# A change to a kernel

A Trainium2 kernel in raw Bass. Each change is traced through the code before it is run; then its result is given, and at the end why.

## The inputs

The reference program's inputs, by name, type and shape:

~~~text
x: float32 [50000, 160]
src: int32 [25000]
dst: int32 [25000]
edge_attr_10: float32 [25000, 10]
edge_attr_16: float32 [25000, 16]
edge_attr_4: float32 [25000, 4]
edge_attr_8: float32 [25000, 8]
node_vec1: float32 [50000, 1]
node_vec1_n2: float32 [50000, 1]
node_vec1_n3: float32 [50000, 1]
L0_gnn_W_sc_s: float32 [64, 64]
L0_gnn_W_sc_v: float32 [32, 32]
L0_gnn_W1_s: float32 [64, 64]
L0_gnn_W1_v: float32 [32, 32]
L0_gnn_W2_s: float32 [96, 64]
L0_gnn_W2_v: float32 [96, 32]
L0_gnn_W3: float32 [96, 1]
L0_gnn_fcW1: float32 [8, 64]
L0_gnn_fcW2: float32 [64, 192]
L1_gnn_W_si0: float32 [64, 64]
L1_gnn_W_si1: float32 [32, 32]
L1_gnn_W_l1_0: float32 [64, 64]
L1_gnn_W_l1_1: float32 [32, 32]
L1_gnn_W_l2_00: float32 [64, 64]
L1_gnn_W_l2_10: float32 [32, 64]
L1_gnn_W_l2_01: float32 [64, 32]
L1_gnn_W_l2_11: float32 [32, 32]
L1_gnn_W_fc1: float32 [10, 100]
L1_gnn_W_fc2: float32 [100, 192]
L2_gnn_Wfc1: float32 [16, 64]
L2_gnn_Wfc2: float32 [64, 192]
L2_gnn_Wsc0: float32 [64, 64]
L2_gnn_Wsc1: float32 [32, 32]
L2_gnn_Wl1_0: float32 [64, 64]
L2_gnn_Wl1_1: float32 [32, 32]
L2_gnn_Wl2_s: float32 [96, 64]
L2_gnn_Wl2_v: float32 [96, 32]
L2_gnn_Wa: float32 [96, 1]
L3_gnn_Ws_sc_a: float32 [64, 64]
L3_gnn_Wv_sc_a: float32 [32, 32]
L3_gnn_Ws_sc_c: float32 [64, 64]
L3_gnn_Wv_sc_c: float32 [32, 32]
L3_gnn_Ws_l1_a: float32 [64, 64]
L3_gnn_Wv_l1_a: float32 [32, 32]
L3_gnn_Ws_l1_c: float32 [64, 64]
L3_gnn_Wv_l1_c: float32 [32, 32]
L3_gnn_W_fc1: float32 [10, 100]
L3_gnn_W_fc2: float32 [100, 192]
L3_gnn_Ws_l2_a: float32 [96, 96]
L3_gnn_Wv_l2_a: float32 [96, 96]
L3_gnn_Ws_l2_c: float32 [96, 96]
L3_gnn_Wv_l2_c: float32 [96, 96]
L3_gnn_Ws_l3: float32 [96, 64]
L3_gnn_Wv_l3: float32 [96, 32]
~~~

## The kernel

This version passes the check below. Parts that the changes do not touch are left out, as marked.

~~~python
import numpy as np
import concourse.bass as bass
from concourse import mybir
from contextlib import ExitStack
N_NODES, N_EDGES = 50000, 25000
S, V = 64, 32
F = S + 3 * V
XW = F + 4
CH = 128
P = 128
BT = 4
NBLK = 100
NP = NBLK * BT * P
NPAIR = 98
NT = 2 * NPAIR
EP = NT * P
EA = 38
RING = 8
TRING = 4
SQRT_LAG = [2, 2, 2, 3]
APPLY_LAG = [4, 3, 3, 4]
STORE_LAG = [5, 4, 4, 5]
A_LEAD = [5, 2, 2, 2]
QUAD = 4
NRING = 8
X_EARLY = 4
OUT_LAG = 7
XGR = 4
AW = 2 + F
AW3 = 2 * F
MW = 24
MF = 96
MC = 4 * MF
# ... lines 34 to 36 left out
XC = 4 + 2 * F + 4 + 2 * 30
EA_AT = 2 * F + 8
W1C = 2 * F
SCC = BT * F + S
FAR = 262144.0
R3 = float(1.0 / np.sqrt(3.0))
C_S, C_X = float(np.sin(np.pi / 8.0)), float(np.cos(np.pi / 8.0))
EPS = 1e-5
SORT_COLS = 784
ZN, ZRUNS = 2592, 25
Z_FIRST, Z_OPEN, Z_PER_PAIR = 9, 4, 3
TWO_PI_HI = 6.28125
TWO_PI_LO = float(2 * np.pi - 6.28125)
GUESS = float(0x5f3759df)
ROUND = 12582912.0
r = lambda n: float(1.0 / np.sqrt(float(n)))
LAYERS = [
# ... lines 54 to 62 left out
NAMES = [
# ... lines 64 to 74 left out
PACKED = [L["hid"] == 64 for L in LAYERS]
FC1C = [P if PACKED[l] else 2 * P for l in range(4)]
FC2C = [384 if PACKED[l] else 192 for l in range(4)]
WAT, WCOLS = [], 0
for l, L in enumerate(LAYERS):
    at = {}
    for key, width in (('fc1', FC1C[l]), ('fc2', FC2C[l]), ('w1', W1C * L["groups"])):
        at[key] = WCOLS
# ... lines 83 to 85 left out
SC_ALL = sum(SCC * m["groups"] for m in LAYERS)
L2_AT, W2_AT, SMALL = 0, 480, 480 + 3 * W2C
V_BLOCKS = [(0, MF, 0, 32), (1, 0, 32, MF), (2, 64, 0, 64), (3, 0, 64, MF), (4, 32, 0, MF)]
# ... lines 89 to 93 left out
        n, at, G = NAMES[l], WAT[l], L["groups"]
# ... lines 95 to 128 left out
def back(k, turn, lag, ring=RING):
    return (k - lag) % ring, turn + (k - lag) // ring
def steps(eng, first, last, steady, body, ring=RING):
    lo, hi = steady
    for q in range(first, lo):
        body(q, q % ring, q // ring)
    with eng.Fori(0, (hi - lo) // ring) as i:
        for k in range(ring):
            body(i * ring + (lo + k), k, i + lo // ring)
    for q in range(hi, last):
        body(q, q % ring, q // ring)
def within(q, lo, hi):
    return lo <= q < hi if isinstance(q, int) else True
def wait(eng, sem, value):
    if isinstance(value, int) and value <= 0:
        return
    eng.wait_ge(sem, value)
def alone(eng, passed):
    eng.sem_inc(passed, 1)
def build(nc, nodes, front, back_rows, gate_rows, pairs, first4, eattr, main, small, self_rows, mark_rows, out):
    f32, i32, bf16 = mybir.dt.float32, mybir.dt.int32, mybir.dt.bfloat16
    ALU, ACT, AX = mybir.AluOpType, mybir.ActivationFunctionType, mybir.AxisListType
    ctx = ExitStack()
    with ctx:
        def sb(name, shape, dt=f32):
            return ctx.enter_context(nc.sbuf_tensor(name, shape, dt))
        def sem(name):
            return ctx.enter_context(nc.semaphore(name))
        def sems(name, n):
            return [sem(f"{name}{i}") for i in range(n)]
        xtab = [nodes] + [nc.dram_tensor(f"x_after_{l}", (NP, F), f32, kind="Internal").ap() for l in range(3)]
        agg = nc.dram_tensor("aggregates", (NP, AW), f32, kind="Internal").ap()
        rec_pairs = nc.dram_tensor("sorted_pairs", (EP, 2), i32, kind="Internal").ap()
        rec_attr = nc.dram_tensor("sorted_attr", (EP, EA), f32, kind="Internal").ap()
        rec_first4 = nc.dram_tensor("sorted_first4", (EP, 4), f32, kind="Internal").ap()
        flag_row = nc.dram_tensor("run_flags", (1, EP), bf16, kind="Internal").ap()
        dst_row0 = nc.dram_tensor("given_dst", (1, EP), f32, kind="Internal").ap()
        wide = sb("wide", [P, EP])
        flags_all = wide[:, 0:EP // 2].bitcast(bf16)
        meta_all = sb("meta_all", [P, NPAIR, MW])
        dst_index = sb("dst_index", [P, NPAIR, 2], i32)
        index_ring = sb("index_ring", [P, XGR, 2], i32)
        mark_ring = sb("mark_ring", [P, XGR, 2, 4])
        dst_marks = sb("dst_marks", [P, NPAIR, 2, 4])
        dst_count = sb("dst_count", [P, NPAIR, 2])
        ident = sb("ident", [P, P])
        ones = sb("ones", [P, 1])
# ... lines 176 to 178 left out
        gate_all = sb("gate_all", [P, NBLK * BT * 3])
# ... lines 180 to 185 left out
        meta = sb("meta", [P, RING, MW])
        xg = sb("xg", [P, XGR, XC])
# ... lines 188 to 192 left out
        arena = sb("arena", [P, NRING * BT * (F + AW)])
# ... lines 194 to 198 left out
        tot = arena[:, o4:o4 + TRING * 2 * (2 + AW3)].rearrange("p (r t c) -> p r t c", r=TRING, t=2)
# ... lines 200 to 206 left out
        attr = sb("attr", [P, NRING, BT, 3])
# ... lines 208 to 213 left out
        gates = sb("gates", [P, NRING, BT, 2])
# ... lines 215 to 217 left out
        def part(a, n, rows=NPAIR):
            return arena[0:rows, a:a + n]
# ... lines 220 to 230 left out
        dst1 = part(3028, 256)
# ... lines 232 to 237 left out
        later1 = part(7020, 256)
# ... lines 239 to 246 left out
        sort_attr = arena[:, 6952:6952 + EA]
        attr_rows = wide[0:NPAIR, EP // 2:EP // 2 + 256 * 4]
        blank = arena[:, 7424:7424 + ZN]
        raw = nT[:, :, :].rearrange("p b c -> p (b c)")[:, 0:SMALL]
        count_last, count_whole, count_past = (part(6720 + NPAIR * n, NPAIR, 1) for n in range(3))
        L2_STRIP = P + 3 * MF
        l2_rows = arena[:, 5364:5364 + 2 * L2_STRIP]
        two_banks = [ctx.enter_context(nc.psum_tensor(f"bank{i}", [P, 1024], f32)) for i in range(4)]
        bank = [two_banks[i // 2][:, (i % 2) * 512:(i % 2) * 512 + 512] for i in range(8)]
        passed_any = sem("passed")
        passed = {e: passed_any for e in ("sp", "gp", "pe", "dve", "act")}
# ... lines 258 to 275 left out
        CHAIN_FLAGS = 9
        counts_ready, counts_turned = sem("counts_ready"), sem("counts_turned")
        blank_ready = sem("blank_ready")
        zeroed = sems("zeroed", Z_OPEN)
        marks_kept = sem("marks_kept")
        marks_in, index_ready, count_chain, dst_ready = sems("marks_in", XGR), sem("index_ready"), sem("count_chain"), sem("dst_ready")
        extra_gated, tot_summed = sem("extra_gated"), sem("tot_summed")
        meta_in, ea_in = sems("meta_in", RING), sems("ea_in", XGR)
        gathered, spread = sems("gathered", RING), sems("spread", RING)
        turned, turned_out = sem("turned"), sem("turned_out")
        h_ready, h_act, f_ready, w_ready = sem("h_ready"), sem("h_act"), sem("f_ready"), sem("w_ready")
        y_ready, wy_ready, dprod_ready, msg_ready = sem("y_ready"), sem("wy_ready"), sem("dprod_ready"), sem("msg_ready")
        fa_out, f_summed, f_free = sem("fa_out"), sem("f_summed"), sem("f_free")
        msg_turned, scanned = sem("msg_turned"), sem("scanned")
        tot_ready, tot_out = sems("tot_ready", 2), sems("tot_out", 2)
        half_done = sem("half_done")
        TRIG_OPS, ROOT_OPS = 7, 12
        x_in, a_in, stored = sems("x_in", NRING), sems("a_in", NRING), sems("stored", NRING)
        nturned, nturned_out, sc_ready = sem("nturned"), sem("nturned_out"), sem("sc_ready")
        abs_ready, first_added, attr_copied = sem("abs_ready"), sem("first_added"), sem("attr_copied")
# ... lines 296 to 303 left out
        slot_uses = [len(range(k, NPAIR, RING)) for k in range(RING)]
        EDGE_STEADY = (RING, 96)
        FIRST_STEADY = (2 * RING, 96)
        NODE_STEADY = (NRING, 96)
        LOADS_STEADY = (NRING, 88)
        def edge_count(l, q):
            return q + (l * NPAIR + 1)
        def slot_count(l, k, turn):
            return turn + (l * slot_uses[k] + 1)
        def given_count(l, k, turn):
            return turn * (RING // XGR) + (k // XGR + l * len(range(k % XGR, NPAIR, XGR)) + 1)
        def node_count(l, b):
            return b + (l * NBLK + 1)
        node_uses = [len(range(k, NBLK, NRING)) for k in range(NRING)]
        def node_slot(l, k, turn):
            return turn + (l * node_uses[k] + 1)
        def bank_of(G, k, j):
            if G == 2:
                return bank[4 + j], 0
            return (bank[4 + 2 * (k % 2)], j * F) if j < 3 else (bank[5 + 2 * (k % 2)], 0)
# ... lines 324 to 327 left out
        def _(sp):
# ... lines 329 to 341 left out
            def bring_flags(c, landed):
                sp.dma_start(flags_all[:, c * piece:(c + 1) * piece], flag_row[:, c * piece:(c + 1) * piece].to_broadcast([P, piece]))\
                    .then_inc(landed, 16)
            bring_flags(0, flags_in_first)
            for l in range(4):
                L = LAYERS[l]
                def edge_loads(q, k, turn):
                    if within(q, 0, NPAIR):
                        pair = q if isinstance(q, int) else sp.snap(q)
                        ea = rec_attr.rearrange("(q t p) c -> p q t c", t=2, p=P)
                        if l or within(q, RING, NPAIR):
                            wait(sp, spread[k], slot_count(l, k, turn - 1) * 32)
                        alone(sp, passed["sp"])
                        sp.dma_start(meta[:, k, :], meta_all[:, bass.ds(pair, 1), :]
                                     .rearrange("p o c -> p (o c)")).then_inc(meta_in[k], 16)
                        wait(sp, turned, edge_count(l, q - XGR))
                        alone(sp, passed["sp"])
                        sp.dma_start(xg[:, k % XGR, EA_AT:XC].rearrange("p (t c) -> p t c", t=2)[:, :, 0:L["rad"]],
# ... lines 360 to 377 left out
                def row_load(b, k):
                    at = b if isinstance(b, int) else sp.snap(b)
                    sp.dma_start(xn[:, place(k)], xrows[bass.ds(at, 1)].rearrange("o p c -> (o p) c")).then_inc(x_in[k], 16)
                for k in range(NRING if l else 0):
                    sp.wait_ge(stored[k], 16 * l * node_uses[k])
                if l == 0:
                    for n in range(Z_OPEN):
                        sp.wait_ge(zeroed[n], 16 * len(range(n, ZRUNS, Z_OPEN)))
                for k in range(X_EARLY):
                    row_load(k, k)
                for k in range(RING):
                    sp.wait_ge(spread[k], 32 * slot_uses[k] * (l + 1))
                def aggregate_load(b, k):
                    at = b if isinstance(b, int) else sp.snap(b)
                    if l in (0, 3):
                        wait(sp, x_added, b + ({0: 1, 3: NBLK + 1}[l] - NRING) if not isinstance(b, int) or b >= NRING else 0)
                    elif not isinstance(b, int) or b >= NRING:
                        wait(sp, sc_ready, 2 * (b + (l * NBLK + 1 - NRING)))
                    alone(sp, passed["sp"])
                    sp.dma_start(an[:, k].rearrange("p t c -> p (t c)"),
                                 arows[bass.ds(at, 1)].rearrange("o p c -> (o p) c")).then_inc(a_in[k], 16)
                def node_loads(b, k, turn):
                    if isinstance(b, int) and b == 0:
# ... lines 401 to 422 left out
        def _(gp):
# ... lines 424 to 454 left out
            gp.engine_nop().then_inc(records_ready, 1)
            gp.wait_ge(meta_ready, 1)
            for l in range(4):
                def edge_moves(q, k, turn):
                    if within(q, 0, NPAIR):
                        gp.wait_ge(meta_in[k], slot_count(l, k, turn) * 16)
                        wait(gp, turned, edge_count(l, q - XGR))
                        if l == 0:
                            wait(gp, y_ready, edge_count(l, q - XGR))
                        alone(gp, passed["gp"])
                        for t in range(2):
                            at = bass.IndirectOffsetOnAxis(ap=meta[:, k, t:t + 1].bitcast(i32), axis=0)
                            if l == 0:
                                gp.indirect_dma_start(xg[:, k % XGR, t * XW:(t + 1) * XW], None, (front, back_rows)[t], at).then_inc(gathered[k], 16)
                            else:
                                gp.indirect_dma_start(xg[:, k % XGR, 4 + t * F:4 + (t + 1) * F], None, xtab[l], at).then_inc(gathered[k], 16)
                    if within(q, 6, NPAIR + 6):
                        kk, tt = back(k, turn, 6)
                        if l == 0 and isinstance(q, int) and q == 6:
                            for n in range(Z_OPEN):
                                gp.wait_ge(zeroed[n], 16 * len(range(n, ZRUNS, Z_OPEN)))
                        if l < 3:
                            gp.wait_ge(tot_out[1], edge_count(l, q - 6))
                        else:
                            gp.wait_ge(tot_summed, q - 5)
                        alone(gp, passed["gp"])
                        for t in range(2):
                            at = bass.IndirectOffsetOnAxis(ap=meta[:, kk, 2 + t:3 + t].bitcast(i32), axis=0)
                            gp.indirect_dma_start(agg, at, tot[:, kk % TRING, t, 0:AW], None,
                                                  bounds_check=NP - 1, oob_is_err=False).then_inc(spread[kk], 16)
                for k in range(NRING):
                    wait(gp, stored[k], l * node_uses[k] * 16)
                steps(gp, 0, NPAIR + 6, EDGE_STEADY, edge_moves)
                if l == 0:
                    gp.wait_ge(gates_in, 16)
                def bring_gates(b, k):
                    at = b * (BT * 3)
                    if not isinstance(b, int):
                        at = gp.snap(at)
                    wait(gp, y_sum, node_count(l, b + 1 - NRING))
                    alone(gp, passed["gp"])
                    gp.tensor_copy(attr[:, k:k + 2].rearrange("p r t c -> p (r t c)"), gate_all[:, bass.ds(at, 2 * BT * 3)])\
                        .then_inc(attr_copied, 2)
# ... lines 498 to 532 left out
                def make_gates(b, k):
                    four = slice(k, k + QUAD)
                    wait(gp, y_sum, b + (QUAD - NRING))
                    gp.wait_ge(sin_ready, b + QUAD)
                    alone(gp, passed["gp"])
                    for n in range(2):
                        last = gp.tensor_tensor(gates[:, four, :, n], waves[:, four, n], attr[:, four, :, 0], ALU.mult)
                    last.then_inc(gates_ready, QUAD)
                def bring_marks(q, k, turn):
                    slot, use = k % XGR, turn * 2 + k // XGR
                    if within(q, XGR, NPAIR + XGR):
                        before = q - XGR if isinstance(q, int) else gp.snap(q - XGR)
                        gp.wait_ge(marks_in[slot], use * 32)
                        alone(gp, passed["gp"])
                        gp.tensor_copy(dst_marks[:, bass.ds(before, 1), :, :].rearrange("p o t c -> p (o t c)"),
                                       mark_ring[:, slot, :, :].rearrange("p t c -> p (t c)")).then_inc(marks_kept, 1)
                    if within(q, 0, NPAIR):
                        pair = q if isinstance(q, int) else gp.snap(q)
                        gp.tensor_copy(index_ring[:, slot, :], dst_index[:, bass.ds(pair, 1), :].rearrange("p o t -> p (o t)")).then_inc(index_ready, 1)
                        gp.wait_ge(index_ready, q + 1)
                        alone(gp, passed["gp"])
                        for t in range(2):
                            at = bass.IndirectOffsetOnAxis(ap=index_ring[:, slot, t:t + 1], axis=0)
                            gp.indirect_dma_start(mark_ring[:, slot, t, :], None, mark_rows, at).then_inc(marks_in[slot], 16)
                def gate_and_add(b, k, turn):
                    part = k % QUAD
                    ahead = QUAD - part
                    coming = (b + ahead, (k + ahead) % NRING, turn + (k + ahead) // NRING)
                    def angle_steps(*which):
                        if within(b, 0, NBLK - QUAD):
                            for n in which:
                                angle_step(n, *coming)
                    if part == 0:
                        if isinstance(b, int) and b == 0:
                            for n in range(7):
                                angle_step(n, b, k, turn)
                        make_gates(b, k)
                    angle_steps(*((), (0,), (3,), (6,))[part])
                    gp.wait_ge(gates_ready, b + 1)
                    gp.wait_ge(a_in[k], node_slot(l, k, turn) * 16)
                    alone(gp, passed["gp"])
                    row = an[:, k, :, 2:AW]
                    x = xn[:, place(k)].rearrange("p (t c) -> p t c", t=BT)
                    gp.tensor_tensor(row, row, gates[:, k, :, 0:1].to_broadcast([P, BT, F]), ALU.mult).then_inc(gated, 1)
                    angle_steps(*((), (1,), (4,), ())[part])
                    gp.wait_ge(gated, b + 1)
                    gp.wait_ge(nturned, node_count(l, b))
                    alone(gp, passed["gp"])
                    gp.tensor_tensor(x, x, row, ALU.add).then_inc(x_added, 1)
                    angle_steps(*((), (2,), (5,), ())[part])
                def add_both(b, k, turn):
                    kk, tt = back(k, turn, 1, NRING)
                    if within(b, 0, NBLK):
                        gp.wait_ge(a_in[k], node_slot(l, k, turn) * 16)
                        gp.wait_ge(nturned, node_count(l, b))
                        alone(gp, passed["gp"])
                        x = xn[:, place(k)].rearrange("p (t c) -> p t c", t=BT)
                        gp.tensor_tensor(x, x, an[:, k, :, 2:AW], ALU.add).then_inc(x_added, 1)
                    if within(b, 1, NBLK + 1):
                        gp.wait_ge(second_gated, b)
                        gp.wait_ge(x_added, b + NBLK)
                        alone(gp, passed["gp"])
                        x = xn[:, place(kk)].rearrange("p (t c) -> p t c", t=BT)
                        gp.tensor_tensor(x[:, 3], x[:, 3], second[:, kk % XGR, 1], ALU.add).then_inc(first_added, 1)
                        gp.wait_ge(first_added, b)
                        alone(gp, passed["gp"])
                        gp.tensor_tensor(x[:, 2:4], x[:, 2:4], second[:, kk % XGR, 2:4], ALU.add).then_inc(second_added, 1)
                def node_moves(b, k, turn):
                    if l and k % 2 == 0 and within(b, 0, NBLK):
                        bring_gates(b, k)
                    if l == 0:
                        gate_and_add(b, k, turn)
                    if l == 1:
                        bring_marks(b, k, turn)
                    if l == 3:
                        add_both(b, k, turn)
                steps(gp, 0, NBLK + (0, NPAIR + XGR - NBLK, 0, 1)[l], NODE_STEADY, node_moves, NRING)
        @block.tensor
        def _(pe):
            pe.wait_ge(ident_ready, 2)
            pe.wait_ge(viol_ready, 1)
            nc.tensor.matmul(bank[0][0:1, 0:1], viol, ones[0:NPAIR, 0:1], start=True, stop=True).then_inc(viol_summed, 1)
            for t in range(2):
                last = nc.tensor.transpose(bank[1][:, t * NPAIR:(t + 1) * NPAIR], dst0[:, t * P:(t + 1) * P],
# ... lines 617 to 626 left out
            last.then_inc(cols_turned, 1)
            pe.wait_ge(counts_ready, 1)
            nc.tensor.transpose(bank[0][0:1, 0:NPAIR], count1[:, 255:256], ident[0:NPAIR, 0:NPAIR])
            nc.tensor.transpose(bank[0][0:1, P:P + NPAIR], run1[:, 255:256], ident[0:NPAIR, 0:NPAIR]).then_inc(counts_turned, 1)
            o = L2_AT
            pe.wait_ge(weights_in, 32)
            for j in range(4):
# ... lines 634 to 654 left out
            for l in range(4):
                L = LAYERS[l]
                G = L["groups"]
# ... lines 658 to 740 left out
                def node_products(b, k, turn):
# ... lines 742 to 757 left out
                    if G == 1:
                        A, B = bank[4 + 2 * (kk % 2)], bank[5 if l == 0 else 5 + 2 * (kk % 2)]
                        fresh = l == 0
                        def last_tile():
                            if not fresh:
                                mm(B[:, 0:F], ident[:, :], an[:, kk, 3, 2:AW], start=True, stop=False)
                            mm(B[:, 0:F], turned_x[4], sc[l][:, 3 * F + S:4 * F + S], start=fresh, stop=False)
                            mm(B[:, 0:S], turned_x[3], sc[l][:, 3 * F:3 * F + S], start=False, stop=True).then_inc(sc_ready, 1)
# ... lines 766 to 781 left out
                    else:
                        two = lambda ap, n: ap.rearrange("p (g c) -> p g c", c=n)
                        W = two(sc[l], SCC)
                        def product(j, lo, hi, c, at, **flags):
                            return mm(two(bank[4 + j][:, 0:2 * F], F)[:, :, lo:hi], turned_x[c], W[:, :, at:at + hi - lo], **flags)
# ... lines 787 to 804 left out
        def _(act):
# ... lines 806 to 809 left out
            def clear(run):
                act.dma_start(zrows[run], blank).then_inc(zeroed[run % Z_OPEN], 16)
# ... lines 812 to 817 left out
            for l in range(4):
                L = LAYERS[l]
                G = L["groups"]
                tb = [bank[4], bank[7]] if G == 1 else [bank[7], bank[7]]
                def edge_copies(q, k, turn):
# ... lines 823 to 827 left out
                    if within(q, 0, NPAIR):
                        act.wait_ge(turned, edge_count(l, q))
                        wait(act, f_ready, edge_count(l, q - 2))
                        nc.scalar.activation(xT[:, k2, :], bank[0][:, 0:3 * P], ACT.Copy).then_inc(turned_out, 1)
                    def totals(t):
                        kk, tt = back(k, turn, 4)
                        act.wait_ge(tot_ready[t], edge_count(l, q - 4))
                        if t == 0 and (l or within(q, 8, NPAIR + 8)):
                            wait(act, spread[k], slot_count(l, k, turn - 1) * 32)
                        if l < 2:
                            last = nc.scalar.activation(tot[:, kk % TRING, t, 0:AW], tb[t][:, 0:AW], ACT.Copy)
                        elif l == 2:
                            nc.scalar.activation(of_extra[:, t:t + 1], tb[t][:, 0:1], ACT.Copy,
                                                 scale=meta[:, kk, 18 + 3 * t:19 + 3 * t]).then_inc(extra_gated, 1)
                            act.wait_ge(extra_gated, 2 * q - (7 - t))
                            alone(act, passed["act"])
                            last = nc.scalar.activation(tot[:, kk % TRING, t, 2:AW], tb[t][:, 2:AW], ACT.Copy,
                                                        scale=of_extra[:, t:t + 1])
                        else:
                            for g in range(2):
                                last = nc.scalar.activation(tot[:, kk % TRING, t, 2 + g * F:2 + (g + 1) * F], tb[t][:, g * F:(g + 1) * F],
                                                            ACT.Copy, scale=meta[:, kk, 19 + 3 * t + g:20 + 3 * t + g])
                        last.then_inc(tot_out[t], 1)
                    if within(q, 4, NPAIR + 4):
                        totals(0)
# ... lines 853 to 865 left out
                        width = FC1C[l]
                        nc.scalar.activation(hT[:, k2, 0:width], bank[1][:, 0:width],
                                             ACT.Silu if L["silu"] else ACT.Relu, scale=L["hs"]).then_inc(h_act, 1)
                steps(act, 0, NPAIR + 4, EDGE_STEADY, edge_copies)
                def sines(b, k):
                    four = slice(k, k + QUAD)
                    act.wait_ge(trig_ready, b + QUAD)
                    wait(act, gates_ready, b + (QUAD - NRING))
                    nc.scalar.activation(trig[:, four, 0], trig[:, four, 5], ACT.Abs).then_inc(abs_ready, QUAD)
                    nc.scalar.activation(waves[:, four, 0, :], trig[:, four, 5], ACT.Sin)
                    act.wait_ge(abs_ready, b + QUAD)
                    nc.scalar.activation(waves[:, four, 1, :], trig[:, four, 0], ACT.Sin, scale=-1.0,
                                         bias=half_pi[:, :]).then_inc(sin_ready, QUAD)
# ... lines 879 to 922 left out
        def _(dve):
            count = [0]
            def link(ins):
                count[0] += 1
                ins.then_inc(chain, 1)
                dve.wait_ge(chain, count[0])
# ... lines 929 to 950 left out
            with dve.If(unsorted > 0):
# ... lines 952 to 958 left out
                CH = EP // SORT_COLS
# ... lines 960 to 962 left out
                    def then(ins, at):
                        ins.then_inc(sort_chain, 1)
                        dve.wait_ge(sort_chain, at)
                        alone(dve, passed["dve"])
# ... lines 967 to 1006 left out
            link(nc.vector.tensor_tensor_scan(count1, same1, later1, 0.0, ALU.mult, ALU.add))
            link(nc.vector.memset(later1, 0.0))
            link(nc.vector.tensor_tensor_scan(run1, same1, later1, 1.0, ALU.mult, ALU.add))
            dve.engine_nop().then_inc(counts_ready, 1)
            dve.wait_ge(cols_turned, 2)
            four = lambda b: b[:, 0:4 * NPAIR].rearrange("p (f q) -> p f q", f=4)
            by_field = lambda ap: ap.rearrange("p q f -> p f q")
# ... lines 1014 to 1040 left out
            last.then_inc(l2_copied, 1)
            dve.wait_ge(counts_turned, 1)
            nc.vector.tensor_copy(count_last, bank[0][0:1, 0:NPAIR])
            link(nc.vector.tensor_copy(count_whole, bank[0][0:1, P:P + NPAIR]))
            link(nc.vector.tensor_tensor_scan(count_past[:, 1:NPAIR], count_whole[:, 0:NPAIR - 1], count_last[:, 0:NPAIR - 1],
                                              0.0, ALU.mult, ALU.add))
            dve.engine_nop().then_inc(counts_ready, 1)
# ... lines 1048 to 1057 left out
            for l in range(4):
                L = LAYERS[l]
                G = L["groups"]
                def scale_self():
                    dve.wait_ge(sc_in, 16 * (l + 1))
                    for g in range(G):
                        for t in range(BT):
                            o = g * SCC + t * F
                            s_end = o + (2 * S if t == 3 else S)
                            in_place(sc[l][:, o:s_end], L["sc"])
                            last = in_place(sc[l][:, s_end:s_end + 3 * V], L["scv"])
                    last.then_inc(sc_scaled, 1)
# ... lines 1070 to 1153 left out
                def node_vectors(b, k, turn):
# ... lines 1155 to 1161 left out
                    R = rstd[:, ka:ka + 2, :]
# ... lines 1163 to 1189 left out
                    def inverse():
                        if l and within(b, late, NBLK + late):
                            dve.wait_ge(std_ready, b + ((l - 1) * NBLK + 1 - late))
                            nc.vector.reciprocal(rstd[:, ki, :], std[:, ki, :]).then_inc(rstd_ready, 1)
                    def negated_mean():
                        if l and within(b, late, NBLK + late):
                            dve.wait_ge(rstd_ready, b + ((l - 1) * NBLK + 1 - late))
                            stt(out=shift[:, ki, :], in0=mv[:, ki, :, 0], scalar=-1.0, in1=rstd[:, ki, :],
                                op0=ALU.mult, op1=ALU.mult).then_inc(shift_ready, 1)
                    def products():
                        if l == 0:
                            dve.wait_ge(gates_ready, b + 1)
                        else:
                            dve.wait_ge(attr_copied, node_count(l, b))
                        if l in (0, 3):
                            dve.wait_ge(x_added, b + {0: 1, 3: NBLK + 1}[l])
                        alone(dve, passed["dve"])
                        if l == 3:
                            dve.wait_ge(sc_ready, base + 1)
                            for g in range(2):
                                for j in range(2):
                                    if g == 1:
                                        dve.wait_ge(half_done, b * 3 + (j + 1))
                                    row = xn[:, place(k), j * F:(j + 1) * F]
                                    stt(out=row, in0=bank[4 + j][:, g * F:(g + 1) * F], scalar=attr[:, k, j, g:g + 1], in1=row,
                                        op0=ALU.mult, op1=ALU.add).then_inc(half_done if g == 0 else y_stt, 1)
                            dve.wait_ge(sc_ready, base + 2)
                            row = xn[:, place(k), 2 * F:3 * F]
                            stt(out=row, in0=bank[6][:, 0:F], scalar=attr[:, k, 2, 0:1], in1=row,
                                op0=ALU.mult, op1=ALU.add).then_inc(half_done, 1)
                            return
                        for d, tiles in enumerate(((3,), (0, 1, 2)) if l == 0 else ((0, 1), (2, 3))):
                            dve.wait_ge(sc_ready, base + (d + 1))
                            for j in tiles:
                                gate = gates[:, k, j, 1:2] if l == 0 else attr[:, k, j, 0:1]
                                ob, o = (bank[5], 0) if l == 0 and j == 3 else bank_of(G, k, j)
                                row = xn[:, place(k), j * F:(j + 1) * F]
                                last = stt(out=row, in0=ob[:, o:o + F], scalar=gate, in1=row, op0=ALU.mult, op1=ALU.add)
                                if j == tiles[-1]:
                                    last.then_inc(y_stt, 1)
                                root()
                    def statistics(ks):
                        for j in range(BT):
                            last = nc.vector.bn_stats(stats[:, ks % 2, j, :], xn[:, place(ks), j * F:(j + 1) * F])
                            if j == BT - 1:
                                last.then_inc(stats_ready, 1)
                            root()
                            if j == 0:
                                inverse()
                            if j == 2:
                                negated_mean()
                    def moments(ks):
                        for j in range(BT):
                            last = nc.vector.bn_aggr(mv[:, ks, j, :], stats[:, ks % 2, j, :])
                            if j == BT - 1:
                                last.then_inc(mv_ready, 1)
                            root(2 if j == BT - 1 else 1)
# ... lines 1247 to 1270 left out
                    dve.wait_ge(stats_ready, node_count(l, b))
                    alone(dve, passed["dve"])
                    moments(k)
                steps(dve, 0, NBLK + (2 if l == 3 else 1), NODE_STEADY, node_vectors, NRING)
                if l == 1:
                    dve.wait_ge(marks_kept, NPAIR)
                    done = [0]
                    def then(ins):
                        done[0] += 1
                        ins.then_inc(count_chain, 1)
                        dve.wait_ge(count_chain, done[0])
                    per_tile = meta_all[:, :, 18:24].rearrange("p q (t c) -> p q t c", t=2)
# ... lines 1283 to 1290 left out
def kernel(**inputs):
# ... lines 1292 to 1294 left out
    rows = lambda n, fill=0: np.full((n, 1), fill)
# ... lines 1296 to 1299 left out
    wide = np.concatenate([marks, np.zeros((N_NODES, 1), np.float32)], axis=1)
    nodes, front, back_rows = below(x), below(np.concatenate([wide, x], axis=1)), below(np.concatenate([x, wide], axis=1))
# ... lines 1302 to 1313 left out
    given = {n: nc.dram_tensor(n, v.shape, mybir.dt.from_np(v.dtype), kind="ExternalInput").ap()
             for n, v in arrays.items()}
    out = nc.dram_tensor("out", (NP, F), mybir.dt.float32, kind="ExternalOutput").ap()
# ... lines 1317 to 1322 left out
~~~

## The check

Each version is built for the chip and then run in the instruction-level simulator with its race detector on. The run must end, and the outputs must be finite and agree with the reference within bounds. A version can fail by a data race, a semaphore race, a deadlock, NaN or inf, wrong values, a read of memory that it has not written, or a refusal by the build. The simulator fills memory that was never written with NaN and refuses most reads of bytes that still belong to an earlier tile.

## Change 1, to the kernel above

~~~diff
--- before.py
+++ after.py
@@ -17,6 +17,10 @@
 EA = 38
 RING = 8
 TRING = 4
+LRING = 32
+HELD = (1, 2)
+SCATTER_LAG = 8
+OWN_GATES = 32
 SQRT_LAG = [2, 2, 2, 3]
 APPLY_LAG = [4, 3, 3, 4]
 STORE_LAG = [5, 4, 4, 5]
@@ -132,9 +136,10 @@
     lo, hi = steady
     for q in range(first, lo):
         body(q, q % ring, q // ring)
-    with eng.Fori(0, (hi - lo) // ring) as i:
-        for k in range(ring):
-            body(i * ring + (lo + k), k, i + lo // ring)
+    if hi > lo:
+        with eng.Fori(0, (hi - lo) // ring) as i:
+            for k in range(ring):
+                body(i * ring + (lo + k), k, i + lo // ring)
     for q in range(hi, last):
         body(q, q % ring, q // ring)
 def within(q, lo, hi):
@@ -167,8 +172,8 @@
         flags_all = wide[:, 0:EP // 2].bitcast(bf16)
         meta_all = sb("meta_all", [P, NPAIR, MW])
         dst_index = sb("dst_index", [P, NPAIR, 2], i32)
-        index_ring = sb("index_ring", [P, XGR, 2], i32)
-        mark_ring = sb("mark_ring", [P, XGR, 2, 4])
+        needed = sb("needed", [1, NBLK], i32)
+        held = wide[:, EP // 2:EP // 2 + LRING * 2 * AW].rearrange("p (r t c) -> p r t c", r=LRING, t=2)
         dst_marks = sb("dst_marks", [P, NPAIR, 2, 4])
         dst_count = sb("dst_count", [P, NPAIR, 2])
         ident = sb("ident", [P, P])
@@ -247,6 +252,8 @@
         sort_attr = arena[:, 6952:6952 + EA]
         attr_rows = wide[0:NPAIR, EP // 2:EP // 2 + 256 * 4]
         blank = arena[:, 7424:7424 + ZN]
+        block_ends = part(10020, NBLK)
+        begun = part(10120, NBLK)
         raw = nT[:, :, :].rearrange("p b c -> p (b c)")[:, 0:SMALL]
         count_last, count_whole, count_past = (part(6720 + NPAIR * n, NPAIR, 1) for n in range(3))
         L2_STRIP = P + 3 * MF
@@ -277,8 +284,8 @@
         counts_ready, counts_turned = sem("counts_ready"), sem("counts_turned")
         blank_ready = sem("blank_ready")
         zeroed = sems("zeroed", Z_OPEN)
-        marks_kept = sem("marks_kept")
-        marks_in, index_ready, count_chain, dst_ready = sems("marks_in", XGR), sem("index_ready"), sem("count_chain"), sem("dst_ready")
+        marks_in, count_chain, dst_ready = sem("marks_in"), sem("count_chain"), sem("dst_ready")
+        needed_ready, landed = sem("needed_ready"), sem("landed")
         extra_gated, tot_summed = sem("extra_gated"), sem("tot_summed")
         meta_in, ea_in = sems("meta_in", RING), sems("ea_in", XGR)
         gathered, spread = sems("gathered", RING), sems("spread", RING)
@@ -349,8 +356,9 @@
                     if within(q, 0, NPAIR):
                         pair = q if isinstance(q, int) else sp.snap(q)
                         ea = rec_attr.rearrange("(q t p) c -> p q t c", t=2, p=P)
-                        if l or within(q, RING, NPAIR):
-                            wait(sp, spread[k], slot_count(l, k, turn - 1) * 32)
+                        freed = edge_count(l, q - RING) if not isinstance(q, int) or q >= RING else edge_count(l, -1)
+                        wait(sp, msg_ready, freed)
+                        wait(sp, tot_out[1], freed)
                         alone(sp, passed["sp"])
                         sp.dma_start(meta[:, k, :], meta_all[:, bass.ds(pair, 1), :]
                                      .rearrange("p o c -> p (o c)")).then_inc(meta_in[k], 16)
@@ -385,14 +393,20 @@
                         sp.wait_ge(zeroed[n], 16 * len(range(n, ZRUNS, Z_OPEN)))
                 for k in range(X_EARLY):
                     row_load(k, k)
-                for k in range(RING):
-                    sp.wait_ge(spread[k], 32 * slot_uses[k] * (l + 1))
+                if l not in HELD:
+                    for k in range(RING):
+                        sp.wait_ge(spread[k], 32 * slot_uses[k] * (l + 1))
+                if l == HELD[0]:
+                    sp.wait_ge(needed_ready, 1)
                 def aggregate_load(b, k):
                     at = b if isinstance(b, int) else sp.snap(b)
                     if l in (0, 3):
                         wait(sp, x_added, b + ({0: 1, 3: NBLK + 1}[l] - NRING) if not isinstance(b, int) or b >= NRING else 0)
                     elif not isinstance(b, int) or b >= NRING:
                         wait(sp, sc_ready, 2 * (b + (l * NBLK + 1 - NRING)))
+                    if l in HELD:
+                        pairs_needed = sp.value_load(needed[0:1, bass.ds(at, 1)], min_val=1, max_val=NPAIR)
+                        sp.wait_ge(landed, pairs_needed + (l - HELD[0]) * NPAIR)
                     alone(sp, passed["sp"])
                     sp.dma_start(an[:, k].rearrange("p t c -> p (t c)"),
                                  arows[bass.ds(at, 1)].rearrange("o p c -> (o p) c")).then_inc(a_in[k], 16)
@@ -455,36 +469,56 @@
             gp.engine_nop().then_inc(records_ready, 1)
             gp.wait_ge(meta_ready, 1)
             for l in range(4):
-                def edge_moves(q, k, turn):
-                    if within(q, 0, NPAIR):
-                        gp.wait_ge(meta_in[k], slot_count(l, k, turn) * 16)
-                        wait(gp, turned, edge_count(l, q - XGR))
+                for k in range(NRING):
+                    wait(gp, stored[k], l * node_uses[k] * 16)
+                def gather(q):
+                    wait(gp, turned, edge_count(l, q - XGR))
+                    if l == 0:
+                        wait(gp, y_ready, edge_count(l, q - XGR))
+                    for t in range(2):
+                        at = bass.IndirectOffsetOnAxis(ap=meta_all[:, q, t:t + 1].bitcast(i32), axis=0)
                         if l == 0:
-                            wait(gp, y_ready, edge_count(l, q - XGR))
-                        alone(gp, passed["gp"])
-                        for t in range(2):
-                            at = bass.IndirectOffsetOnAxis(ap=meta[:, k, t:t + 1].bitcast(i32), axis=0)
-                            if l == 0:
-                                gp.indirect_dma_start(xg[:, k % XGR, t * XW:(t + 1) * XW], None, (front, back_rows)[t], at).then_inc(gathered[k], 16)
-                            else:
-                                gp.indirect_dma_start(xg[:, k % XGR, 4 + t * F:4 + (t + 1) * F], None, xtab[l], at).then_inc(gathered[k], 16)
-                    if within(q, 6, NPAIR + 6):
-                        kk, tt = back(k, turn, 6)
-                        if l == 0 and isinstance(q, int) and q == 6:
+                            gp.indirect_dma_start(xg[:, q % XGR, t * XW:(t + 1) * XW], None, (front, back_rows)[t], at).then_inc(gathered[q % RING], 16)
+                        else:
+                            gp.indirect_dma_start(xg[:, q % XGR, 4 + t * F:4 + (t + 1) * F], None, xtab[l], at).then_inc(gathered[q % RING], 16)
+                def scatter(p, t):
+                    if l < 3:
+                        gp.wait_ge(tot_out[t], edge_count(l, p))
+                    else:
+                        gp.wait_ge(tot_summed, p + 1)
+                    rows = held[:, p % LRING, t, :] if l in HELD else tot[:, p % TRING, t, 0:AW]
+                    at = bass.IndirectOffsetOnAxis(ap=meta_all[:, p, 2 + t:3 + t].bitcast(i32), axis=0)
+                    gp.indirect_dma_start(agg, at, rows, None, bounds_check=NP - 1, oob_is_err=False).then_inc(spread[p % RING], 16)
+                def has_landed(first, p):
+                    for k in range(RING):
+                        uses = len(range(k, p + 1, RING))
+                        if uses:
+                            gp.wait_ge(spread[k], slot_count(l, k, uses - 1) * 32)
+                    gp.sem_inc(landed, p + 1 - first)
+                if l in HELD:
+                    sent = 0
+                    for q in range(NPAIR):
+                        gather(q)
+                        while sent < (q - SCATTER_LAG + 1) * 4 // 3:
+                            scatter(sent // 2, sent % 2)
+                            sent += 1
+                    counted = 0
+                    for n in range(sent, 2 * NPAIR):
+                        scatter(n // 2, n % 2)
+                        if n % 2:
+                            has_landed(counted, n // 2 - 3)
+                            counted = n // 2 - 2
+                    has_landed(counted, NPAIR - 1)
+                else:
+                    for q in range(NPAIR + 6):
+                        if q < NPAIR:
+                            gather(q)
+                        if l == 0 and q == 6:
                             for n in range(Z_OPEN):
                                 gp.wait_ge(zeroed[n], 16 * len(range(n, ZRUNS, Z_OPEN)))
-                        if l < 3:
-                            gp.wait_ge(tot_out[1], edge_count(l, q - 6))
-                        else:
-                            gp.wait_ge(tot_summed, q - 5)
-                        alone(gp, passed["gp"])
-                        for t in range(2):
-                            at = bass.IndirectOffsetOnAxis(ap=meta[:, kk, 2 + t:3 + t].bitcast(i32), axis=0)
-                            gp.indirect_dma_start(agg, at, tot[:, kk % TRING, t, 0:AW], None,
-                                                  bounds_check=NP - 1, oob_is_err=False).then_inc(spread[kk], 16)
-                for k in range(NRING):
-                    wait(gp, stored[k], l * node_uses[k] * 16)
-                steps(gp, 0, NPAIR + 6, EDGE_STEADY, edge_moves)
+                        if q >= 6:
+                            for t in range(2):
+                                scatter(q - 6, t)
                 if l == 0:
                     gp.wait_ge(gates_in, 16)
                 def bring_gates(b, k):
@@ -538,22 +572,10 @@
                     for n in range(2):
                         last = gp.tensor_tensor(gates[:, four, :, n], waves[:, four, n], attr[:, four, :, 0], ALU.mult)
                     last.then_inc(gates_ready, QUAD)
-                def bring_marks(q, k, turn):
-                    slot, use = k % XGR, turn * 2 + k // XGR
-                    if within(q, XGR, NPAIR + XGR):
-                        before = q - XGR if isinstance(q, int) else gp.snap(q - XGR)
-                        gp.wait_ge(marks_in[slot], use * 32)
-                        alone(gp, passed["gp"])
-                        gp.tensor_copy(dst_marks[:, bass.ds(before, 1), :, :].rearrange("p o t c -> p (o t c)"),
-                                       mark_ring[:, slot, :, :].rearrange("p t c -> p (t c)")).then_inc(marks_kept, 1)
-                    if within(q, 0, NPAIR):
-                        pair = q if isinstance(q, int) else gp.snap(q)
-                        gp.tensor_copy(index_ring[:, slot, :], dst_index[:, bass.ds(pair, 1), :].rearrange("p o t -> p (o t)")).then_inc(index_ready, 1)
-                        gp.wait_ge(index_ready, q + 1)
-                        alone(gp, passed["gp"])
-                        for t in range(2):
-                            at = bass.IndirectOffsetOnAxis(ap=index_ring[:, slot, t:t + 1], axis=0)
-                            gp.indirect_dma_start(mark_ring[:, slot, t, :], None, mark_rows, at).then_inc(marks_in[slot], 16)
+                def bring_marks(q):
+                    for t in range(2):
+                        at = bass.IndirectOffsetOnAxis(ap=dst_index[:, q, t:t + 1], axis=0)
+                        gp.indirect_dma_start(dst_marks[:, q, t, :], None, mark_rows, at).then_inc(marks_in, 16)
                 def gate_and_add(b, k, turn):
                     part = k % QUAD
                     ahead = QUAD - part
@@ -598,15 +620,25 @@
                         alone(gp, passed["gp"])
                         gp.tensor_tensor(x[:, 2:4], x[:, 2:4], second[:, kk % XGR, 2:4], ALU.add).then_inc(second_added, 1)
                 def node_moves(b, k, turn):
-                    if l and k % 2 == 0 and within(b, 0, NBLK):
+                    if l == 3 and k % 2 == 0 and within(b, 0, NBLK):
                         bring_gates(b, k)
                     if l == 0:
                         gate_and_add(b, k, turn)
-                    if l == 1:
-                        bring_marks(b, k, turn)
                     if l == 3:
                         add_both(b, k, turn)
-                steps(gp, 0, NBLK + (0, NPAIR + XGR - NBLK, 0, 1)[l], NODE_STEADY, node_moves, NRING)
+                if l in HELD:
+                    gp.sem_inc(attr_copied, OWN_GATES)
+                    marked = 0
+                    for b in range(OWN_GATES, NBLK, 2):
+                        while l == 1 and marked < NPAIR and 66 + 2.6 * marked < 3.4 * (b - 3):
+                            bring_marks(marked)
+                            marked += 1
+                        bring_gates(b, b % NRING)
+                    if l == 1:
+                        for q in range(marked, NPAIR):
+                            bring_marks(q)
+                else:
+                    steps(gp, 0, NBLK + (l == 3), NODE_STEADY, node_moves, NRING)
         @block.tensor
         def _(pe):
             pe.wait_ge(ident_ready, 2)
@@ -627,6 +659,7 @@
             last.then_inc(cols_turned, 1)
             pe.wait_ge(counts_ready, 1)
             nc.tensor.transpose(bank[0][0:1, 0:NPAIR], count1[:, 255:256], ident[0:NPAIR, 0:NPAIR])
+            nc.tensor.matmul(bank[0][0:1, 3 * P:3 * P + NBLK], ones[0:NPAIR, 0:1], begun, start=True, stop=True)
             nc.tensor.transpose(bank[0][0:1, P:P + NPAIR], run1[:, 255:256], ident[0:NPAIR, 0:NPAIR]).then_inc(counts_turned, 1)
             o = L2_AT
             pe.wait_ge(weights_in, 32)
@@ -832,20 +865,25 @@
                     def totals(t):
                         kk, tt = back(k, turn, 4)
                         act.wait_ge(tot_ready[t], edge_count(l, q - 4))
-                        if t == 0 and (l or within(q, 8, NPAIR + 8)):
+                        slot = (q - 4) % LRING if l in HELD else kk % TRING
+                        to = held if l in HELD else tot
+                        if l in HELD:
+                            if t == 0 and q - 4 >= LRING:
+                                wait(act, spread[kk], slot_count(l, kk, tt - LRING // RING) * 32)
+                        elif t == 0 and (l or within(q, 8, NPAIR + 8)):
                             wait(act, spread[k], slot_count(l, k, turn - 1) * 32)
                         if l < 2:
-                            last = nc.scalar.activation(tot[:, kk % TRING, t, 0:AW], tb[t][:, 0:AW], ACT.Copy)
+                            last = nc.scalar.activation(to[:, slot, t, 0:AW], tb[t][:, 0:AW], ACT.Copy)
                         elif l == 2:
                             nc.scalar.activation(of_extra[:, t:t + 1], tb[t][:, 0:1], ACT.Copy,
                                                  scale=meta[:, kk, 18 + 3 * t:19 + 3 * t]).then_inc(extra_gated, 1)
                             act.wait_ge(extra_gated, 2 * q - (7 - t))
                             alone(act, passed["act"])
-                            last = nc.scalar.activation(tot[:, kk % TRING, t, 2:AW], tb[t][:, 2:AW], ACT.Copy,
+                            last = nc.scalar.activation(to[:, slot, t, 2:AW], tb[t][:, 2:AW], ACT.Copy,
                                                         scale=of_extra[:, t:t + 1])
                         else:
                             for g in range(2):
-                                last = nc.scalar.activation(tot[:, kk % TRING, t, 2 + g * F:2 + (g + 1) * F], tb[t][:, g * F:(g + 1) * F],
+                                last = nc.scalar.activation(to[:, slot, t, 2 + g * F:2 + (g + 1) * F], tb[t][:, g * F:(g + 1) * F],
                                                             ACT.Copy, scale=meta[:, kk, 19 + 3 * t + g:20 + 3 * t + g])
                         last.then_inc(tot_out[t], 1)
                     if within(q, 4, NPAIR + 4):
@@ -866,7 +904,7 @@
                         width = FC1C[l]
                         nc.scalar.activation(hT[:, k2, 0:width], bank[1][:, 0:width],
                                              ACT.Silu if L["silu"] else ACT.Relu, scale=L["hs"]).then_inc(h_act, 1)
-                steps(act, 0, NPAIR + 4, EDGE_STEADY, edge_copies)
+                steps(act, 0, NPAIR + 4, (NPAIR + 4, NPAIR + 4) if l in HELD else EDGE_STEADY, edge_copies)
                 def sines(b, k):
                     four = slice(k, k + QUAD)
                     act.wait_ge(trig_ready, b + QUAD)
@@ -1007,6 +1045,10 @@
             link(nc.vector.tensor_tensor_scan(count1, same1, later1, 0.0, ALU.mult, ALU.add))
             link(nc.vector.memset(later1, 0.0))
             link(nc.vector.tensor_tensor_scan(run1, same1, later1, 1.0, ALU.mult, ALU.add))
+            nc.vector.memset(later1, 1.0)
+            link(nc.vector.memset(begun, float(BT * P)))
+            link(nc.vector.tensor_tensor_scan(block_ends, later1[:, 0:NBLK], begun, 0.0, ALU.mult, ALU.add))
+            link(nc.vector.tensor_scalar(begun, block_ends, dst1[:, 0:1], None, ALU.is_gt))
             dve.engine_nop().then_inc(counts_ready, 1)
             dve.wait_ge(cols_turned, 2)
             four = lambda b: b[:, 0:4 * NPAIR].rearrange("p (f q) -> p f q", f=4)
@@ -1041,6 +1083,7 @@
             last.then_inc(l2_copied, 1)
             dve.wait_ge(counts_turned, 1)
             nc.vector.tensor_copy(count_last, bank[0][0:1, 0:NPAIR])
+            nc.vector.tensor_scalar(needed[:, :], bank[0][0:1, 3 * P:3 * P + NBLK], 1.0, None, ALU.max).then_inc(needed_ready, 1)
             link(nc.vector.tensor_copy(count_whole, bank[0][0:1, P:P + NPAIR]))
             link(nc.vector.tensor_tensor_scan(count_past[:, 1:NPAIR], count_whole[:, 0:NPAIR - 1], count_last[:, 0:NPAIR - 1],
                                               0.0, ALU.mult, ALU.add))
@@ -1199,7 +1242,7 @@
                     def products():
                         if l == 0:
                             dve.wait_ge(gates_ready, b + 1)
-                        else:
+                        elif l == 3 or not isinstance(b, int) or b >= OWN_GATES:
                             dve.wait_ge(attr_copied, node_count(l, b))
                         if l in (0, 3):
                             dve.wait_ge(x_added, b + {0: 1, 3: NBLK + 1}[l])
@@ -1221,7 +1264,12 @@
                         for d, tiles in enumerate(((3,), (0, 1, 2)) if l == 0 else ((0, 1), (2, 3))):
                             dve.wait_ge(sc_ready, base + (d + 1))
                             for j in tiles:
-                                gate = gates[:, k, j, 1:2] if l == 0 else attr[:, k, j, 0:1]
+                                if l == 0:
+                                    gate = gates[:, k, j, 1:2]
+                                elif isinstance(b, int) and b < OWN_GATES:
+                                    gate = gate_all[:, b * BT * 3 + 3 * j:b * BT * 3 + 3 * j + 1]
+                                else:
+                                    gate = attr[:, k, j, 0:1]
                                 ob, o = (bank[5], 0) if l == 0 and j == 3 else bank_of(G, k, j)
                                 row = xn[:, place(k), j * F:(j + 1) * F]
                                 last = stt(out=row, in0=ob[:, o:o + F], scalar=gate, in1=row, op0=ALU.mult, op1=ALU.add)
@@ -1271,9 +1319,9 @@
                     dve.wait_ge(stats_ready, node_count(l, b))
                     alone(dve, passed["dve"])
                     moments(k)
-                steps(dve, 0, NBLK + (2 if l == 3 else 1), NODE_STEADY, node_vectors, NRING)
+                steps(dve, 0, NBLK + (2 if l == 3 else 1), (OWN_GATES, 96) if l in HELD else NODE_STEADY, node_vectors, NRING)
                 if l == 1:
-                    dve.wait_ge(marks_kept, NPAIR)
+                    dve.wait_ge(marks_in, 16 * NT)
                     done = [0]
                     def then(ins):
                         done[0] += 1
~~~

### Trace

**Step 1. The diff, in order.**
- Constants: `LRING` 32, `HELD` (1, 2), `SCATTER_LAG` 8, `OWN_GATES` 32.
- `steps`: the Fori is skipped when hi equals lo.
- SBUF: `index_ring` and `mark_ring` go; `needed` [1, 100] i32 and `held` (a view of `wide`) come; `block_ends` and `begun` are put in `arena`.
- Semaphores: `marks_kept` and `index_ready` go, `marks_in` becomes single, `needed_ready` and `landed` are new.
- SP: meta slots are freed by `msg_ready` and `tot_out[1]`; for layers 1 and 2 the all-`spread` wait becomes a per-block `landed` wait.
- GpSimd: gathers and scatters are unrolled and index from `meta_all`; layers 1 and 2 scatter from `held`; marks go straight to `dst_marks`; gates of the first 32 blocks are not copied.
- PE: one matmul into bank 0, columns 384 to 483.
- ACT: totals go to `held` in layers 1 and 2, with a new `spread` wait; these loops are unrolled.
- DVE: computes `begun` and `needed`, reads `gate_all` for early blocks, and has a later steady start.

**Step 2. Space and shape of `held`.** EP is 98·256 = 25088, so EP//2 is 12544. `held` takes 32·2·162 = 10368 columns and ends at 22912, within 25088. The flags use columns 0 to 12543. `attr_rows` shares the upper half, but it belongs to preparation and `held` is first written in layer 1. `blank` ends at 7424+2592 = 10016, `block_ends` is 10020 to 10119 and `begun` is 10120 to 10219; `arena` has 8·4·322 = 10304 columns. Disjoint and in bounds.

**Step 3. Is `needed` right?** The scan gives 512, 1024, up to 51200. `is_gt` against `dst1[:, 0:1]` marks each pair whose first destination lies below the block end. The matmul has K=98, M=1, N=100 in one bank, at columns clear of both transposes (0 to 97 and 128 to 225). Its `start=True` clears bits, and nothing accumulates there. The bank 0 results are read after `counts_turned`, attached to a later PE instruction; the Trainium skill's tensor engine page says matmuls complete in program order. The last pair starts at edge 24832, below 25000, so it has a real destination and the last block needs all 98. The maximum with 1 matches `min_val=1`. SP waits for `needed_ready` before `value_load`. This count holds, provided left-out lines do not want `later1` as zeros afterwards.

**Step 4. Gates.** GpSimd adds 32 and then copies for b = 32, 34, ..., 98, each adding 2: 32+68 = 100 per layer, which agrees with `node_count`. At b=32 DVE needs l·100+33, and the first copy brings l·100+34. Blocks 0 to 31 are unrolled integers, because the steady range is (32, 96), so they take the `gate_all` branch; the Fori covers 32 to 95 and 96 onward take `attr`. `gate_all` was waited on by GpSimd through `gates_in` before layer 0 gates, which DVE waited on through `gates_ready`. Ordered.

**Step 5. Marks.** There are 196 gathers of 16 on one semaphore, and the sole wait is `16 * NT`, the full total. A full total cannot be met early. Each gather has its own destination and no ring slot is reused.

**Step 6. Meta slots.** ACT reads `meta[:, kk, 18...]` in totals, and GpSimd no longer reads `meta`. For q=8 in layer 1, `freed` is 99, so pair 0 of that layer must have its second total out. For q below 8 it is 98·l. The printed readers are covered; the rest of `edge_vectors` is left out.

**Step 7. Columns 0:2 in layer 2.** ACT writes only `2:AW` there, while the scatter reads all of `AW`. Layer 1 wrote `0:AW` in all 32 slots, so those bytes are initialized.

**Step 8. Who may meet the `spread` waits?** Both scatters of pair p add 16 to `spread[p % 8]`. In the earlier code ACT waited for pair q-8 before writing totals of pair q-4. Pair p had therefore landed before the scatter of p+4, and certainly before that of p+8, which shares the semaphore. The new ACT line is `if t == 0 and q - 4 >= LRING: wait(act, spread[kk], slot_count(l, kk, tt - LRING // RING) * 32)`.

Layer 1, first trips: pairs 0 to 31 write `held` with no `spread` wait. GpSimd sends `(q - SCATTER_LAG + 1) * 4 // 3` halves after gather q. At q=20 that is 17 halves, so pair 8's first scatter is issued. The gather loop has waits on `turned` and `tot_out`, none on `spread`. No `spread` wait here keeps pairs 0 and 8 from being in flight together on `spread[0]`.

Middle trip: at ACT q=36, pair 32 reuses slot 0. kk=0 and tt=4, so the target is 32·(13+0+1) = 448. Layer 0 left 32·13 = 416, so 32 more increments are needed. GpSimd near q=39 has sent 42 halves, up to pair 20, so pairs 0, 8 and 16 may all have been issued on `spread[0]`. On the `spread` waits alone, the 32 could be a mixture of their engine completions.

**Step 9. Does something else order those scatters?** They share the GpSimd queue. The Trainium skill's page "DMA: Bandwidth & Descriptors" says two DMAs in flight on one semaphore can let a wait pass before the earlier has fully landed, because the later one's engine completions fill the count, and that one queue does not order completion. No printed `spread` wait closes this; whether the waits on `turned` do depends on PE's waits, which are in left-out lines. If they do not, ACT may overwrite `held[:, 0]` while pair 0's scatter still reads it.

**Step 10. Does `has_landed` have the same fault?** At the end of the gather loop `sent` is 90·4//3 = 120. Pair 60 is then sent at n=120 and 121, and `has_landed(0, 57)` follows. For k=2 it waits for the count through pair 50, while pair 58 is already issued on `spread[2]`. For k=3 it is 51 against 59, and for k=4 it is 52 against 60. ACT's `spread` waits reach back only to pairs 32 behind, so by themselves they do not prove 50 landed. Later calls are better: `has_landed(p)` is preceded by `has_landed(p-1)`, which precedes the scatter of p+3, whose partner p-5 was already counted. At the last call all 98 are full totals. The increments of `landed` are 58, then 1 each for n//2 = 61 to 97 (37), then 3: 98 in all. The total is correct; on the `spread` waits alone, the first call is ambiguous.

**Step 11. Early aggregate loads and `arena`.** Removing the all-`spread` wait also removes proof that the edge phase is over. `landed` at 58 implies gather 97, hence turned through pair 93, while pairs 94 to 97 may still be computing. `tot` no longer matters there in layers 1 and 2. Whether other edge buffers before `o4` share columns with `an` or with later x slots is in left-out lines, and `node_loads` is partly left out, so this stays open and carries no verdict.

**Step 12. Cross-layer reuse of `held`.** Layer 2's first 32 pairs do not wait on `spread`. The last block of layer 1 needs 98 landed, its store follows, and GpSimd waits for all `stored` before gathering. That orders the reuse, given that `landed` is honest for all pairs; the last call waits for full totals, so it is.

**Step 13. Weighing.** `needed`, the gates, the marks and the space hold on the printed lines. The ring of eight `spread` semaphores no longer matches the 32 slots of `held`. The first place met is ACT's wait at layer 1, pair 32; the `has_landed(0, 57)` wait comes later with the same shape. A data race on `held` would only follow from it, and the possible `arena` overlap is later still. The forecast is a semaphore race, with some doubt over whether the detector treats DMAs of one queue as ordered.

Verdict before the run: it fails with a semaphore race (chance of passing: 38 in 100).

### Result

The version failed with a data race.

~~~text
RaceCondition: Single-core race (core 0)
WRITE(arena) without proper synchronization with prior op READ(arena) which is DVE instruction #4160, but this WRITE is only synchronized with DVE instructions through #4151. The current op is SDMA packets on HWDGE queue of SP (qSPDynamicHW) engines 0,1,2,3,4,5,6,7,8,9,10,11,12,13,14,15 (#613 on engine 0).
Prior Instruction I-23120 : DVE TensorTensor out=[dt.float32@msg_set:[[1536, 128], [96, 8], [1, 64]]] in=[dt.float32@arena_set+512:[[10304, 128], [96, 8], [1, 64]], dt.float32@bank1_set+512:[[1024, 128], [160, 2], [0, 4], [1, 64]]] op=AluOpType.mult 
Current Instruction I-936 :  SP DMACopy out=[dt.float32@arena_set:[[10304, 128], [1, 648]]] in=[dt.float32@aggregates_set:[[648, 128], [1, 648]]] queue=qSPDynamicHW mode=Copy oob_is_err=True cce_op=AluOpType.bypass single_packet=False ant_dge_precooked=True  update:S[a_in0]+=16
~~~

## Trying a fix

Step 11 found it: SP's 648-column load on `a_in0` meets DVE #4160's edge-phase read of `arena`, being ordered only through #4151. SP must wait for the last pair's `tot_out[1]`. Steps 8 to 10 suspect another missing order, on `spread`: a wait before each pair's scatters would supply it.

~~~diff
--- before.py
+++ after.py
@@ -397,4 +397,6 @@
                     for k in range(RING):
                         sp.wait_ge(spread[k], 32 * slot_uses[k] * (l + 1))
+                if l in HELD:
+                    sp.wait_ge(tot_out[1], edge_count(l, NPAIR - 1))
                 if l == HELD[0]:
                     sp.wait_ge(needed_ready, 1)
@@ -487,4 +489,6 @@
                     else:
                         gp.wait_ge(tot_summed, p + 1)
+                    if l in HELD and t == 0:
+                        gp.wait_ge(spread[p % RING], slot_count(l, p % RING, p // RING - 1) * 32)
                     rows = held[:, p % LRING, t, :] if l in HELD else tot[:, p % TRING, t, 0:AW]
                     at = bass.IndirectOffsetOnAxis(ap=meta_all[:, p, 2 + t:3 + t].bitcast(i32), axis=0)
~~~

The old `spread` wait proved the end of the edge phase through `tot_out[1]`; the new wait keeps that proof without waiting for the scatters. The wait in `scatter` asks only for pair p-8, already issued, or for the previous layer's total, so neither wait should close a cycle. The main risk is a second race hidden so far, likely between the remaining scatters into `agg` and early block loads if indirect rows are judged conservatively. Chance of passing: 66 in 100.

The patched version passed the check.

The run confirms that the two waits together pass; it tried neither alone, so that the wait in `scatter` was needed is not proven, and nothing was run on a chip. The patch cures the fault. "without waiting for the scatters" is too broad: ACT's totals of pair 97 wait for the `spread` count through pair 65.

## Why change 1 failed

Two uses of the same bytes on different queues, one of them a write, need a chain of waits that reaches the last reader; for the early blocks a wait on `landed` counts only part of the pairs, so it does not reach the operands of the last ones. Before the change SP's wait for every `spread` carried that chain, since each scatter followed its pair's `tot_out[1]`. PE's waits on the way from DVE's products to `tot_out[1]` are in left-out lines; that they lead there is inferred from the versions that passed. The missing order comes from the code, so a chip could load aggregates over operands still being read (not run).

The trace in hindsight. Step 11 reached the place, "Removing the all-`spread` wait also removes proof that the edge phase is over", and then left it without weight. Printed code carried it further. `arena` has NRING·BT·(F+AW) = 10304 columns, exactly the size of the node rows and aggregates of eight slots, and `tot` sits in it at `o4`. That made it likely that an edge buffer in `arena` overlaps node storage; the placement itself is in left-out lines, and the message shows the overlap. The dropped wait was the fence before aggregate loads.

SP's own `freed` waits count only to pair 89. Whether `turned` through 93 also orders DVE's products of pairs 90 to 93 depends on PE's waits, which are in left-out lines.

Steps 8 and 10 recount correctly: 17 halves, 448, 42 halves, 120, and 58+37+3 = 98. Step 13's ranking was wrong, as the check reported a data race on `arena` and no semaphore race. The patched version orders the `spread` increments too, so its pass does not tell whether the check would have accepted them as they were.

To carry over. When a wait for all of a phase's work is replaced by a wait for the data one load needs, list every buffer that load's destination overlaps and find what still orders the earlier phase's last readers.
